# A change to a kernel

A Trainium2 kernel in Tile for eight cores. Each change is traced through the code before it is run; then its result is given, and at the end why.

## The inputs

From the reference program:

~~~python
kernel_name = 'mk_adaln_ffn_d2_seqx_r8_23f270'
~~~

The reference program's inputs, by name, type and shape, before any split over the cores:

~~~text
x: bfloat16 [2, 512, 128]
cond_1024: bfloat16 [2, 128]
mask_Bx1x1xS_ff0: bfloat16 [2, 1, 1, 512]
L0_cond_c_attn_w: bfloat16 [128, 384]
L0_cond_c_attn_b: bfloat16 [384]
L0_cond_c_proj_w: bfloat16 [128, 128]
L0_cond_c_proj_b: bfloat16 [128]
L0_cond_uk_w: bfloat16 [128, 128]
L0_cond_uk_b: bfloat16 [128]
L0_cond_uv_w: bfloat16 [128, 128]
L0_cond_uv_b: bfloat16 [128]
L0_ffn_expert_tokens: bfloat16 [8, 128]
L0_ffn_W1: bfloat16 [8, 128, 512]
L0_ffn_b1: bfloat16 [8, 512]
L0_ffn_W2: bfloat16 [8, 512, 512]
L0_ffn_b2: bfloat16 [8, 512]
L0_ffn_W3: bfloat16 [8, 512, 128]
L0_ffn_b3: bfloat16 [8, 128]
L1_cond_weight: bfloat16 [1, 128, 128, 1]
L1_ffn_gate_w: bfloat16 [128, 8]
L1_ffn_c_fc: bfloat16 [8, 128, 512]
L1_ffn_fc_bias: bfloat16 [8, 1, 512]
L1_ffn_c_proj: bfloat16 [8, 512, 128]
L1_ffn_proj_bias: bfloat16 [8, 1, 128]
~~~

## The kernel

This version passes the check below. Lines that stand in the diff are not repeated here, as marked.

~~~python
import concourse.bass as bass
import concourse.tile as tile
from concourse import mybir
F32 = mybir.dt.float32
BF = mybir.dt.bfloat16
ALU = mybir.AluOpType
AF = mybir.ActivationFunctionType
AX = mybir.AxisListType
NEG = -30000.0
SQ8 = 8.0 ** 0.5
CAP = 320.0
def input_shard_spec():
    return {
        "x": ("core_a", None, None),
        "cond_1024": ("core_a", None),
        "mask_Bx1x1xS_ff0": ("core_a", None, None, None),
        "L0_cond_uk_w": (("core_b", "hbm"), None),
        "L0_cond_uv_w": (("core_b", "hbm"), None),
        "L0_cond_uk_b": (("core_b", "hbm"),),
        "L0_cond_uv_b": (("core_b", "hbm"),),
    }
# ... lines 22 to 28 stand in the diff
    with tc.sbuf_pool(name="c", bufs=1) as cp, tc.sbuf_pool(name="w", bufs=3) as wp, \
            tc.psum_pool(name="ps", bufs=1) as pp:
        def T(shape, dt, name):
            return cp.tile(shape, dt, name=name)
        def S1(shape=(128, 512), dt=F32):
            return pp.tile(list(shape), dt, name="s1", tag="s1", bufs=3)
        def S2(shape=(128, 512), dt=F32):
            return pp.tile(list(shape), dt, name="s2", tag="s2", bufs=2)
        def MM(shape=(128, 512), dt=F32):
            return pp.tile(list(shape), dt, name="mm", tag="mm", bufs=2)
        x_sb = T([128, 4, 128], BF, "x_sb")
# ... lines 40 to 50 stand in the diff
        SP.dma_start(out=ukb, in_=ins["L0_cond_uk_b"][:].unsqueeze(0))
        SP.dma_start(out=uk[:, 1], in_=ins["L0_cond_uv_w"][:, :])
        SP.dma_start(out=uvb, in_=ins["L0_cond_uv_b"][:].unsqueeze(0))
# ... lines 54 to 70 stand in the diff
        POOL.memset(warm[:], 0.0)
        ACT.activation(out=warm[:], in_=warm[:], func=AF.Exp)
        POOL.memset(onesb[:, 0:128], 1.0)
        POOL.affine_select(out=idb[:], in_=onesb[:, 0:128], pattern=[[-1, 128]], compare_op=ALU.is_equal,
                           fill=0.0, base=0, channel_multiplier=1)
# ... lines 76 to 82 stand in the diff
        zer = T([128, 128], BF, "zer")
# ... lines 84 to 94 stand in the diff
        bm = T([128, 4], F32, "bm")
        DVE.memset(bm[:], 0.0)
        for a in range(4):
            DVE.memset(bm[32 * a:32 * a + 32, a:a + 1], 1.0)
        pid = DVE.partition_id()
        jj = pid % 4
        msel = T([128, 4, 4, 32], BF, "msel")
        DVE.memset(msel[:], 0.0)
        Va = T([128, 4, 4, 9], BF, "Va")
        DVE.memset(Va[:], 1.0)
        onef = T([1, 128], F32, "onef")
        DVE.memset(onef[:], 1.0)
        tri = T([128, 128], BF, "tri")
        POOL.affine_select(out=tri[:], in_=zer[:], pattern=[[-1, 128]], compare_op=ALU.is_ge,
                           fill=NEG, base=0, channel_multiplier=1)
        bdv = T([4, 4, 9], BF, "bdv")
        POOL.affine_select(out=bdv[:], in_=onesb[0:4, 0:36].rearrange("p (a d) -> p a d", a=4),
                           pattern=[[-1, 4], [0, 9]], compare_op=ALU.is_equal, fill=0.0, base=0,
# ... lines 113 to 118 stand in the diff
        POOL.dma_start(out=ball[0:8, :], in_=ins["L0_ffn_b1"][:, :])
        POOL.dma_start(out=ball[8:16, :], in_=ins["L0_ffn_b2"][:, :])
        POOL.dma_start(out=ball[16:24, :], in_=ins["L1_ffn_fc_bias"][:, 0, :])
        POOL.dma_start(out=pbr, in_=ins["L0_cond_c_proj_b"][:].unsqueeze(0))
        et = T([8, 128], BF, "et")
        POOL.dma_start(out=et[:], in_=ins["L0_ffn_expert_tokens"][:, :])
        b3 = T([8, 128], BF, "b3")
        POOL.dma_start(out=b3[:], in_=ins["L0_ffn_b3"][:, :])
        w1c = T([128, 128], BF, "w1c")
        POOL.dma_start(out=w1c[:], in_=ins["L1_cond_weight"][0, :, :, 0])
# ... lines 129 to 134 stand in the diff
        fb1 = T([128, 4, 512], BF, "fb1")
        POOL.memset(fb1[:], 0.0)
        POOL.dma_start(out=fb1[0:1], in_=ins["L1_ffn_fc_bias"].rearrange("(e t) o d -> o e t d", t=2)[:, :, 0])
# ... lines 138 to 164 stand in the diff
        def mine(ap):
            return ap.rearrange("p (g a d) -> p g a d", g=4, a=4)[:, bass.ds(jj, 1)].rearrange("p o a d -> p (o a) d")
        keep_warm(4)
        xT = T([128, 512], BF, "xT")
        xt_v = xT.rearrange("p (i k) -> p k i", k=4)
        xa_p, xb_p = S1((128, 2, 128), BF), S2((128, 2, 128), BF)
        for k in range(4):
            PE.transpose((xa_p, xb_p)[k // 2][:, k % 2], x_sb[:, k], idb[:])
        DVE.tensor_copy(out=xt_v[:, 0:2], in_=xa_p[:])
        ACT.copy(out=xt_v[:, 2:4], in_=xb_p[:])
        DVE.tensor_copy(out=wkp[:, :, 1:9], in_=mine(wa[:, 128:256]))
        DVE.tensor_copy(out=ar4[:, 1, :, 1:9], in_=mine(ba[:, 128:256]))
        DVE.tensor_copy(out=ar4[:, 0, :, 1:9], in_=mine(ba[:, 0:128]))
# ... lines 178 to 185 stand in the diff
        bc_p = MM()
        PE.matmul(bc_p[:, 0:1], lhsT=arow[:, 1], rhs=onesb[0:1, 0:1], start=True, stop=True)
        PE.matmul(bc_p[:, 1:2], lhsT=arow[:, 0], rhs=onesb[0:1, 0:1], start=True, stop=True)
        bcol = T([128, 2], F32, "bcol")
# ... lines 190 to 196 stand in the diff
        def kz(a):
            DVE.tensor_scalar(out=KZ[:, a], in0=KT[:], scalar1=bm[:, a:a + 1], scalar2=None, op0=ALU.mult)
        DVE.tensor_scalar(out=KT[:, 0:256], in0=k_p[0][:], scalar1=bcol[:, 0:1], scalar2=None, op0=ALU.add)
        ACT.activation(out=KT[:, 256:512], in_=k_p[1][:], func=AF.Identity, bias=bcol[:, 0:1])
        ACT.activation(out=Q1[:, 384:512], in_=q_p[:, 384:512], func=AF.Identity, bias=bcol[:, 1:2])
        ACT.activation(out=Q1[:, 0:384], in_=q_p[:, 0:384], func=AF.Identity, bias=bcol[:, 1:2])
        kz(0)
        kz(1)
        kz(2)
        m1 = T([128, 4, 4], F32, "m1")
        PT = T([128, 4, 4, 4, 128], BF, "PT")
        PI = T([4, 4, 128], BF, "PI")
        O = T([128, 4, 4, 8], F32, "O")
        OS = T([32, 2, 4, 128], F32, "OS")
        rec = T([128, 4, 4], F32, "rec")
        ic = T([128, 4], BF, "ic")
        kim = T([128, 4], BF, "kim")
        vim = T([4, 4, 9], BF, "vim")
        sim = T([128, 16], F32, "sim")
        UN = {3: [[0], [1], [2], [3]], 2: [[0], [1], [2], [3]], 1: [[0, 1], [2, 3]], 0: [[0, 1, 2, 3]]}
        def qsl(qb):
            return slice(128 * qb, 128 * qb + 128)
        def p1(qb, u):
            w, hs = 128 * (qb + 1), UN[qb][u]
            s_p = S1()
            for i, a in enumerate(hs):
                dg = s_p[:, w * i + w - 128:w * i + w]
                PE.matmul(dg, lhsT=idb[:], rhs=tri[:], start=i == 0, stop=False)
                if qb:
                    PE.matmul(s_p[:, w * i:w * i + w - 128], lhsT=Q1[:, qsl(qb)], rhs=KZ[:, a, 0:w - 128],
                              start=False, stop=False)
                PE.matmul(dg, lhsT=Q1[:, qsl(qb)], rhs=KZ[:, a, qsl(qb)], start=False, stop=i == len(hs) - 1)
            DVE.tensor_reduce(out=m1[:, qb, hs[0]:hs[-1] + 1], in_=s_p[:, 0:w * len(hs)].rearrange("p (h k) -> p h k", k=w),
                              axis=AX.X, op=ALU.max)
        def mx(qb):
            DVE.tensor_tensor(out=msel[:, qb, :, 0:1], in0=m1[:, qb].unsqueeze(2), in1=sim[:, 4 * qb:4 * qb + 4].unsqueeze(2),
                              op=ALU.max)
        q2m, q2s, ops = {}, {}, {}
        def q2(qb):
            mm = q2m[qb] = MM()
            PE.matmul(mm[:, 0:128], lhsT=wqp.rearrange("p a r -> p (a r)"), rhs=xT[:, qsl(qb)], start=True, stop=False)
            PE.matmul(mm[:, 0:128], lhsT=msel[:, qb].rearrange("p a r -> p (a r)"), rhs=idb[:], start=False, stop=True)
            q2s[qb] = wp.tile([128, 128], BF, name="q2")
            if qb > 1:
                ACT.activation(out=q2s[qb][:], in_=mm[:, 0:128], func=AF.Identity, bias=bcol[:, 1:2])
            else:
                DVE.tensor_scalar(out=q2s[qb][:], in0=mm[:, 0:128], scalar1=bcol[:, 1:2], scalar2=None, op0=ALU.add)
        def pi(qb):
            mm = q2m[qb]
            PE.matmul(mm[0:4, 128:256], lhsT=kim[:], rhs=q2s[qb][:], start=True, stop=True)
            ACT.activation(out=PI[:, qb], in_=mm[0:4, 128:256], func=AF.Exp, scale=1.0 / SQ8)
        def p2(qb, u):
            w, hs = 128 * (qb + 1), UN[qb][u]
            s_p = S2()
            for i, a in enumerate(hs):
                for kb in range(qb, -1, -1):
                    dst = s_p[:, w * i + 128 * kb:w * i + 128 * kb + 128]
                    if kb == qb:
                        PE.matmul(dst, lhsT=tri[:], rhs=idb[:], start=i == 0, stop=False)
                    PE.matmul(dst, lhsT=KZ[:, a, qsl(kb)], rhs=q2s[qb][:], start=False,
                              stop=kb == 0 and i == len(hs) - 1)
            ACT.activation(out=PT[:, qb, hs[0]:hs[-1] + 1, 0:qb + 1],
                           in_=s_p[:, 0:w * len(hs)].rearrange("p (h k q) -> p h k q", h=len(hs), q=128),
                           func=AF.Exp, scale=1.0 / SQ8)
        def av(qb):
            mm = ops[qb] = MM()
            PE.matmul(mm[:, 0:36], lhsT=PI[:, qb], rhs=vim.rearrange("p a d -> p (a d)"), start=True, stop=False)
            for a in range(4):
# ... lines 265 to 270 stand in the diff
            DVE.tensor_mul(out=O[:, qb], in0=o3[:, :, 0:8], in1=rec[:, qb].unsqueeze(2).to_broadcast([128, 4, 8]))
        def flip(qb, eng):
            f_p = S1((32, 128))
            PE.transpose(f_p[:], O[:, qb].rearrange("p a d -> p (a d)"), idf[:])
            src = f_p.rearrange("p (i j) -> p j i", j=4).unsqueeze(1).to_broadcast([32, 2, 4, 32])
            if eng is DVE:
                DVE.tensor_copy(out=OS[:, :, :, 32 * qb:32 * qb + 32], in_=src)
            else:
                ACT.copy(out=OS[:, :, :, 32 * qb:32 * qb + 32], in_=src)
        def image_a():
            uT_p = S2((128, 2, 32), BF)
            for t in range(2):
                PE.transpose(uT_p[:, t], uk[:, t], idb[0:32, 0:32])
            ic_p = MM()
            PE.matmul(ic_p[:, 0:4], lhsT=img, rhs=onesb[0:1, 0:4], start=True, stop=True)
            ACT.copy(out=ic[:], in_=ic_p[:, 0:4])
            ACT.copy(out=ukp[:, :, 1:9], in_=uT_p[:, 0].rearrange("p (a d) -> p a d", a=4))
            ACT.copy(out=uvp[:, :, 0:8], in_=uT_p[:, 1].rearrange("p (a d) -> p a d", a=4))
            ACT.copy(out=ar4[:, 2, :, 1:9], in_=ukb.rearrange("p (a d) -> p a d", a=4))
            ACT.copy(out=uvr[:, :, 0:8], in_=uvb.rearrange("p (a d) -> p a d", a=4))
        def image_b():
            mm = MM()
            PE.matmul(mm[:, 4:8], lhsT=ukp.rearrange("p a r -> p (a r)"), rhs=ic[:], start=True, stop=False)
            PE.matmul(mm[:, 4:8], lhsT=arow[:, 2], rhs=onesb[0:1, 0:4], start=False, stop=True)
            PE.matmul(mm[0:4, 8:44], lhsT=ic[:], rhs=uvp.rearrange("p a d -> p (a d)"), start=True, stop=False)
            PE.matmul(mm[0:4, 8:44], lhsT=onesb[0:1, 0:4], rhs=uvr.rearrange("p a d -> p (a d)"), start=False, stop=True)
            DVE.tensor_mul(out=kim[:], in0=mm[:, 4:8], in1=bm[:])
            DVE.tensor_mul(out=vim[:], in0=mm[0:4, 8:44].rearrange("p (a d) -> p a d", a=4), in1=bdv[:])
        def image_c():
            mm = MM()
            for qb in range(4):
                PE.matmul(mm[:, 4 * qb:4 * qb + 4], lhsT=Q1[:, qsl(qb)], rhs=kim[:], start=True, stop=True)
            ACT.copy(out=sim[:], in_=mm[:, 0:16])
        def vproj():
            v_p = S2()
            for k in range(4):
                vv = v_p[:, 32 * k:32 * k + 32]
# ... lines 308 to 332 stand in the diff
        p1(3, 3)
        image_c()
        mx(3)
# ... lines 336 to 440 stand in the diff
            PE.matmul(sc_p[:], lhsT=onef[:], rhs=WE[0:1, 2], start=False, stop=True)
            top = T([128, 8], F32, "top")
            DVE.max(out=top[:], in_=sc_p[:])
            DVE.tensor_scalar(out=w0[:], in0=sc_p[:], scalar1=top[:, 1:2], scalar2=0.5, op0=ALU.is_ge, op1=ALU.mult)
        def gate_c():
            w0T_p = MM((8, 128))
            PE.transpose(w0T_p[:], w0[:], idf[:])
            w0T = T([8, 128], BF, "w0T")
            DVE.tensor_copy(out=w0T[:], in_=w0T_p[:])
            xb_p = MM((128, 128))
            PE.matmul(xb_p[:], lhsT=w0T[:], rhs=b3[:], start=True, stop=False)
            PE.matmul(xb_p[:], lhsT=xTo[:], rhs=idb[:], start=False, stop=True)
            DVE.tensor_copy(out=acc[:], in_=xb_p[:])
        xTo = T([128, 128], BF, "xTo")
        DVE.tensor_copy(out=xTo[:], in_=xt_v[:, bass.ds(jj, 1)].rearrange("p j i -> p (j i)"))
        def hidden(p, brow, name):
            tmp = wp.tile([128, 4, 128], F32, name="tmp")
            DVE.tensor_add(out=tmp[:], in0=p[:], in1=bT[:, brow].unsqueeze(2).to_broadcast([128, 4, 128]))
            h = wp.tile([128, 4, 128], BF, name=name)
# ... lines 460 to 478 stand in the diff
                PE.matmul(y_p[:], lhsT=h2s[e][:, k], rhs=W3[:, e, k], start=k == 0, stop=k == 3)
            if e >= 6:
                DVE.scalar_tensor_tensor(out=acc[:], in0=y_p[:], scalar=w0[:, e:e + 1], in1=acc[:],
                                         op0=ALU.mult, op1=ALU.add)
            else:
                yw = wp.tile([128, 128], F32, name="yw")
                ACT.activation(out=yw[:], in_=y_p[:], func=AF.Identity, scale=w0[:, e:e + 1])
# ... lines 486 to 492 stand in the diff
        mid0(1)
        gate_c()
        down0(0)
        up0(3)
        MAT = T([128, 2, 4, 128], BF, "MAT")
        for e in range(2, 8):
            mid0(e)
# ... lines 500 to 507 stand in the diff
                wmT = T([128, 128], F32, "wmT")
                ACT.copy(out=wmT[:], in_=wmT_p[:])
            if e == 5:
                DVE.tensor_scalar(out=MAT[:, 0], in0=tbl[:, bass.ds(3 - jj, 4)], scalar1=sel[:, 0:1], scalar2=sel[:, 1:2],
                                  op0=ALU.mult, op1=ALU.add)
                DVE.tensor_scalar(out=MAT[:, 1], in0=tbl[:, bass.ds(3 - jj, 4)], scalar1=sel[:, 1:2], scalar2=None,
                                  op0=ALU.mult)
            if e == 7:
                gb = [S1((128, 4, 128)), S1((128, 4, 128))]
                for t in range(2):
                    for c in range(4):
# ... lines 519 to 532 stand in the diff
            if e % 2 == 0:
                if g_p is None:
                    g_p = S1((128, 4, 128))
                    for c in range(4):
                        PE.matmul(g_p[:, c], lhsT=fb1[:, e // 2].rearrange("o (m c) -> o c m", c=4)[:, c],
                                  rhs=e0[:], start=c == 0, stop=False)
                for c in range(4):
                    PE.matmul(g_p[:, c], lhsT=f1v[:, c], rhs=xcb[:], start=False, stop=c == 3)
                gs[e] = wp.tile([128, 4, 128], BF, name="h1")
                ACT.activation(out=gs[e][:], in_=g_p[:], func=AF.Gelu)
            else:
                g_p = S1((128, 4, 128))
# ... lines 545 to 553 stand in the diff
            y1 = y1s[pair][:, 0 if first else 1]
            y1s[e, "y"] = y1
            PE.matmul(y1, lhsT=e0[:], rhs=pb1[:, e], start=True, stop=False)
# ... lines 557 to 562 stand in the diff
        DVE.max(out=tp1[:], in_=lg_p[:])
        M = T([128, 16], BF, "M")
        DVE.tensor_scalar(out=M[:, 0:8], in0=lg_p[:], scalar1=tp1[:, 0:1], scalar2=None, op0=ALU.is_ge)
        DVE.scalar_tensor_tensor(out=M[:, 8:16], in0=lg_p[:], scalar=tp1[:, 1:2], in1=M[:, 0:8],
                                 op0=ALU.is_ge, op1=ALU.subtract)
        G = T([128, 8, 16], BF, "G")
        with tc.collective(replica_groups=[list(range(8))], shared_outs=[G[:]], sems=1) as cc:
# ... lines 570 to 628 stand in the diff
            inc = cc.remote_dma_broadcast_einops(ev[:], fin[:], remote_sem=recv, repeat="R p f -> S p R f")
            cc.wait_inc(recv, inc, acquire=[ev[:]])
        SP.dma_start(out=outs[0].rearrange("b (i j) d -> i b (j d)", j=4),
                     in_=ev.rearrange("p (b j) d -> p b (j d)", b=2))
~~~

## The check

Each version is built for the chip and then run in the instruction-level simulator with its race detector on. The run must end, and the outputs must be finite and agree with the reference within bounds. A version can fail by a data race, a semaphore race, a deadlock, NaN or inf, wrong values, a read of memory that it has not written, or a refusal by the build. The simulator fills memory that was never written with NaN and refuses most reads of bytes that still belong to an earlier tile. Tile gives a tile its slot at its first write; tiles of one tag take their slots in the order in which the code first writes them, while other ready work may be reordered; a deadlock over slots is found when the kernel is built. The race detector takes semaphore waits and drains, with what follows from them, as order. Queue order serves between TensorE's matmuls and transposes, except in the row-tile case below; on another engine it does not order a compute instruction's write after an earlier compute instruction's read, whatever the distance. It also counts as data races, when nothing orders them, two engines on one PSUM bank and 32-partition quadrant, reads included; two matmuls from different row tiles of one tiling mode into one bank and quadrant; and two Pool instructions in which different Q7 cores both read or both write the same 16 partitions, the cores being counted from each operand's start partition. A wait on an engine's compute instruction covers its earlier compute instructions. Most reads of SBUF or PSUM bytes last written under another tensor's name are refused, padding included.

## Change 1, to the kernel above

~~~diff
--- before.py
+++ after.py
@@ -22,7 +22,7 @@
 def kernel(tc, ins, outs):
     nc = tc.nc
     with tc.manual_schedule(engines={mybir.EngineType.PE, mybir.EngineType.Activation, mybir.EngineType.DVE,
-                                    mybir.EngineType.Pool}):
+                                    mybir.EngineType.Pool, mybir.EngineType.SP}):
         _kernel(tc, nc, ins, outs)
 def _kernel(tc, nc, ins, outs):
     PE, ACT, DVE, POOL, SP = nc.tensor, nc.scalar, nc.vector, nc.gpsimd, nc.sync
@@ -40,11 +40,13 @@
         SP.dma_start(out=x_sb[:], in_=ins["x"][0].rearrange("(p k) d -> p k d", k=4))
         wa = T([128, 384], BF, "wa")
         SP.dma_start(out=wa[:], in_=ins["L0_cond_c_attn_w"][:, :])
-        rows = T([1, 1408], BF, "rows")
+        rows = T([1, 896], BF, "rows")
+        mrow = T([128, 512], BF, "mrow")
+        DVE.memset(mrow[:], 0.0)
         ba, img, ukb, uvb = rows[:, 0:384], rows[:, 384:512], rows[:, 512:544], rows[:, 544:576]
-        pbr, mrow = rows[:, 768:896], rows[:, 896:1408]
+        pbr = rows[:, 768:896]
         SP.dma_start(out=ba, in_=ins["L0_cond_c_attn_b"][:].unsqueeze(0))
-        SP.dma_start(out=mrow, in_=ins["mask_Bx1x1xS_ff0"][0, 0])
+        SP.dma_start(out=mrow[0:1], in_=ins["mask_Bx1x1xS_ff0"][0, 0])
         SP.dma_start(out=img, in_=ins["cond_1024"][:, :])
         uk = T([32, 2, 128], BF, "uk")
         SP.dma_start(out=uk[:, 0], in_=ins["L0_cond_uk_w"][:, :])
@@ -54,17 +56,16 @@
         W1 = T([128, 8, 512], BF, "W1")
         W2 = T([128, 8, 4, 512], BF, "W2")
         W3 = T([128, 8, 4, 128], BF, "W3")
-        for e in range(8):
+        def load0(e):
             SP.dma_start(out=W1[:, e], in_=ins["L0_ffn_W1"][e])
             w2 = ins["L0_ffn_W2"][e].rearrange("(p k) n -> p k n", k=4)
             SP.dma_start(out=W2[:, e, 0:2], in_=w2[:, 0:2])
             SP.dma_start(out=W2[:, e, 2:4], in_=w2[:, 2:4])
             SP.dma_start(out=W3[:, e], in_=ins["L0_ffn_W3"][e].rearrange("(p k) n -> p k n", k=4))
+        for e in range(6):
+            load0(e)
         F1 = T([128, 8, 512], BF, "F1")
         F2 = T([128, 8, 4, 128], BF, "F2")
-        for e in range(8):
-            SP.dma_start(out=F1[:, e], in_=ins["L1_ffn_c_fc"][e])
-            SP.dma_start(out=F2[:, e], in_=ins["L1_ffn_c_proj"][e].rearrange("(p k) n -> p k n", k=4))
         onesb = T([128, 512], BF, "onesb")
         idb = T([128, 128], BF, "idb")
         warm = T([1, 8], F32, "warm")
@@ -76,7 +77,8 @@
         DVE.memset(onesb[:, 128:512], 1.0)
         wqp = T([128, 4, 32], BF, "wqp")
         wkp = T([128, 4, 32], BF, "wkp")
-        arow = T([1, 4, 128], BF, "arow")
+        arow = T([1, 3, 128], BF, "arow")
+        am = T([128, 4, 32], BF, "am")
         ukp = T([128, 4, 32], BF, "ukp")
         uvp = T([128, 4, 9], BF, "uvp")
         uvr = T([1, 4, 9], BF, "uvr")
@@ -84,11 +86,12 @@
         DVE.memset(wqp[:], 0.0)
         DVE.memset(wkp[:], 0.0)
         DVE.memset(arow[:], 0.0)
+        DVE.memset(am[:], 0.0)
         DVE.memset(zer[:], 0.0)
         ar4 = arow.rearrange("o t (a r) -> o t a r", a=4)
         DVE.memset(ar4[:, 0, :, 9:10], 1.0)
         DVE.memset(ar4[:, 1:3, :, 0:1], -1.0)
-        DVE.memset(ar4[:, 3, :, 9:10], SQ8)
+        DVE.memset(am[0:1, :, 9:10], SQ8)
         DVE.memset(ukp[:], 0.0)
         DVE.memset(uvp[:], 0.0)
         DVE.memset(uvr[:], 1.0)
@@ -113,6 +116,17 @@
                            channel_multiplier=1)
         idf = T([128, 128], F32, "idf")
         POOL.tensor_copy(out=idf[:], in_=idb[:])
+        cst = T([128, 3, 8], F32, "cst")
+        POOL.memset(cst[:], 0.0)
+        POOL.memset(cst[:, 0, 4:8], 1.0)
+        POOL.memset(cst[:, 1, 0:4], 1.0)
+        POOL.memset(cst[0:64, 2, 4:8], 1.0)
+        POOL.memset(cst[64:128, 2, 0:4], 1.0)
+        perm = T([128, 2, 2, 64], BF, "perm")
+        for u in range(2):
+            for d in range(2):
+                POOL.tensor_copy(out=perm[:, u, d].rearrange("q (g p) -> q g p", g=4),
+                                 in_=idb.rearrange("q (g u p) -> q g u p", g=4, u=2)[:, :, u])
         wpj = T([128, 128], BF, "wpj")
         POOL.dma_start(out=wpj[:], in_=ins["L0_cond_c_proj_w"][:, :])
         ball = T([24, 512], BF, "ball")
@@ -129,6 +143,16 @@
         gw = T([128, 8], BF, "gw")
         POOL.dma_start(out=gw[:], in_=ins["L1_ffn_gate_w"][:, :])
         gwf = T([128, 8], F32, "gwf")
+        wm = T([128, 128], F32, "wm")
+        tbl = T([128, 7, 128], BF, "tbl")
+        ob3 = onesb[:, 0:384].rearrange("p (t i) -> p t i", t=3)
+        POOL.affine_select(out=tbl[:, 0:3], in_=ob3, pattern=[[0, 3], [1, 128]], compare_op=ALU.is_ge,
+                           fill=0.0, base=0, channel_multiplier=-1)
+        POOL.affine_select(out=tbl[:, 3:7], in_=onesb.rearrange("p (t i) -> p t i", t=4), pattern=[[0, 4], [1, 128]],
+                           compare_op=ALU.is_gt, fill=0.0, base=0, channel_multiplier=-1)
+        mh = T([128, 1], F32, "mh")
+        POOL.memset(mh[:], -0.5)
+        POOL.tensor_copy(out=gwf[:], in_=gw[:])
         pb1 = T([128, 8, 128], BF, "pb1")
         POOL.memset(pb1[:], 0.0)
         POOL.dma_start(out=pb1[0:1], in_=ins["L1_ffn_proj_bias"].rearrange("e o d -> o e d"))
@@ -138,27 +162,8 @@
         e0 = T([128, 128], BF, "e0")
         POOL.memset(e0[:], 0.0)
         POOL.memset(e0[0:1], 1.0)
-        tbl = T([128, 7, 128], BF, "tbl")
-        ob3 = onesb[:, 0:384].rearrange("p (t i) -> p t i", t=3)
-        POOL.affine_select(out=tbl[:, 0:3], in_=ob3, pattern=[[0, 3], [1, 128]], compare_op=ALU.is_ge,
-                           fill=0.0, base=0, channel_multiplier=-1)
-        POOL.affine_select(out=tbl[:, 3:7], in_=onesb.rearrange("p (t i) -> p t i", t=4), pattern=[[0, 4], [1, 128]],
-                           compare_op=ALU.is_gt, fill=0.0, base=0, channel_multiplier=-1)
-        cst = T([128, 3, 8], F32, "cst")
-        POOL.memset(cst[:], 0.0)
-        POOL.memset(cst[:, 0, 4:8], 1.0)
-        POOL.memset(cst[:, 1, 0:4], 1.0)
-        POOL.memset(cst[0:64, 2, 4:8], 1.0)
-        POOL.memset(cst[64:128, 2, 0:4], 1.0)
-        perm = T([128, 2, 2, 64], BF, "perm")
-        for u in range(2):
-            for d in range(2):
-                POOL.tensor_copy(out=perm[:, u, d].rearrange("q (g p) -> q g p", g=4),
-                                 in_=idb.rearrange("q (g u p) -> q g u p", g=4, u=2)[:, :, u])
-        mh = T([128, 1], F32, "mh")
-        POOL.memset(mh[:], -0.5)
-        POOL.tensor_copy(out=gwf[:], in_=gw[:])
         dum = pp.tile([128, 512], F32, name="dum", tag="dum", bufs=1)
+        sel = T([128, 3], F32, "sel")
         def keep_warm(n, cols=512):
             for _ in range(n):
                 PE.matmul(dum[:, 0:cols], lhsT=onesb[:, 0:128], rhs=onesb[:, 0:cols], start=True, stop=True)
@@ -178,8 +183,8 @@
         DVE.tensor_copy(out=wqp[:, :, 1:9], in_=mine(wa[:, 0:128]))
         k_p = [S1((128, 256)), S2((128, 256))]
         for t in range(2):
-            PE.matmul(k_p[t][:], lhsT=arow[:, 3], rhs=mrow[:, 256 * t:256 * t + 256], start=True, stop=False)
-        keep_warm(1, 256)
+            PE.matmul(k_p[t][:], lhsT=am.rearrange("p a r -> p (a r)"), rhs=mrow[:, 256 * t:256 * t + 256], start=True, stop=False)
+        keep_warm(2, 256)
         for t in range(2):
             PE.matmul(k_p[t][:], lhsT=wkp.rearrange("p a r -> p (a r)"), rhs=xT[:, 256 * t:256 * t + 256],
                       start=False, stop=True)
@@ -190,7 +195,8 @@
         DVE.tensor_copy(out=bcol[:], in_=bc_p[:, 0:2])
         q_p = S1()
         PE.matmul(q_p[:], lhsT=wqp.rearrange("p a r -> p (a r)"), rhs=xT[:], start=True, stop=True)
-        keep_warm(3)
+        keep_warm(5, 256)
+        DVE.tensor_copy(out=sel[:].unsqueeze(2), in_=cst[:, :, bass.ds(7 - pid, 1)])
         Q1 = T([128, 512], BF, "Q1")
         KT = T([128, 512], BF, "KT")
         KZ = T([128, 4, 512], BF, "KZ")
@@ -265,6 +271,21 @@
                 for kb in range(qb + 1):
                     PE.matmul(mm[:, 9 * a:9 * a + 9], lhsT=PT[:, qb, a, kb], rhs=Va[:, kb, a],
                               start=False, stop=kb == qb and a == 3)
+        def av10():
+            mm = MM()
+            for qb in (1, 0):
+                c0 = 36 * qb
+                PE.matmul(mm[:, c0:c0 + 36], lhsT=PI[:, qb], rhs=vim.rearrange("p a d -> p (a d)"),
+                          start=qb == 1, stop=False)
+                for a in range(4):
+                    for kb in range(qb + 1):
+                        PE.matmul(mm[:, c0 + 9 * a:c0 + 9 * a + 9], lhsT=PT[:, qb, a, kb], rhs=Va[:, kb, a],
+                                  start=False, stop=kb == qb and a == 3 and qb == 0)
+            o3 = mm[:, 0:72].rearrange("p (q a d) -> p (q a) d", q=2, a=4)
+            r3 = rec[:, 0:2].rearrange("p q a -> p (q a)").unsqueeze(2)
+            DVE.reciprocal(out=r3, in_=o3[:, :, 8:9])
+            DVE.tensor_mul(out=O[:, 0:2].rearrange("p q a d -> p (q a) d"), in0=o3[:, :, 0:8],
+                           in1=r3.to_broadcast([128, 8, 8]))
         def norm(qb):
             o3 = ops[qb][:, 0:36].rearrange("p (a d) -> p a d", a=4)
             DVE.reciprocal(out=rec[:, qb].unsqueeze(2), in_=o3[:, :, 8:9])
@@ -308,25 +329,58 @@
                 PE.matmul(vv, lhsT=xT[:, qsl(k)], rhs=wv.rearrange("p a d -> p (a d)"), start=True, stop=False)
                 PE.matmul(vv, lhsT=onesb[0:1, 0:128], rhs=bv.rearrange("p a d -> p (a d)"), start=False, stop=True)
             ACT.copy(out=Va[:, :, :, 0:8], in_=v_p[:, 0:128].rearrange("p (k a d) -> p k a d", k=4, d=8))
-        sel = T([128, 3], F32, "sel")
         wpu = T([128, 2, 128], BF, "wpu")
-        wm = T([128, 128], F32, "wm")
-        late = {}
+        bT = T([128, 24, 4], F32, "bT")
+        etT = T([128, 8], F32, "etT")
+        pcol = T([128, 1], F32, "pcol")
+        wT = T([128, 2, 128], F32, "wT")
+        WE = T([128, 3, 8], F32, "WE")
+        sq = T([128, 128], F32, "sq")
+        ssq = T([128, 1], F32, "ssq")
+        dn = T([128, 1], F32, "dn")
         def late_a():
-            late["w"] = S1((128, 2, 128))
+            w_p = S2((128, 2, 128))
             for u in range(2):
-                PE.matmul(late["w"][:, u], lhsT=perm[:, u].rearrange("q d r -> q (d r)"), rhs=wpj[:], start=True, stop=True)
-            DVE.tensor_copy(out=sel[:].unsqueeze(2), in_=cst[:, :, bass.ds(7 - pid, 1)])
-            DVE.tensor_scalar(out=wpu[:], in0=late["w"][:], scalar1=sel[:, 2:3], scalar2=None, op0=ALU.mult)
+                PE.matmul(w_p[:, u], lhsT=perm[:, u].rearrange("q d r -> q (d r)"), rhs=wpj[:], start=True, stop=True)
+            ACT.activation(out=wpu[:], in_=w_p[:], func=AF.Identity, scale=sel[:, 2:3])
         def late_b():
-            ib_p = S1((128, 128))
-            PE.matmul(ib_p[:], lhsT=onesb[0:1, 0:128], rhs=img, start=True, stop=True)
-            DVE.scalar_tensor_tensor(out=wm[:], in0=ib_p[:], scalar=128.0 ** -0.5, in1=w1c[:], op0=ALU.mult, op1=ALU.mult)
+            bT_p = S2((128, 4, 24), BF)
+            for c in range(4):
+                PE.transpose(bT_p[:, c], ball.rearrange("r (p c) -> r c p", c=4)[:, c], idb[0:24, 0:24])
+            ACT.copy(out=bT.rearrange("p r c -> p c r"), in_=bT_p[:])
+        def late_c():
+            ib_p = S2((128, 256))
+            PE.matmul(ib_p[:, 0:128], lhsT=onesb[0:1, 0:128], rhs=img, start=True, stop=True)
+            PE.matmul(ib_p[:, 128:129], lhsT=pbr, rhs=onesb[0:1, 0:1], start=True, stop=True)
+            ACT.activation(out=wm[:], in_=ib_p[:, 0:128], func=AF.Identity, scale=128.0 ** -0.5)
+            ACT.copy(out=pcol[:], in_=ib_p[:, 128:129])
+        def late_d():
+            etT_p = S2((128, 8), BF)
+            PE.transpose(etT_p[:], et[:], idb[0:8, 0:8])
+            ACT.copy(out=etT[:], in_=etT_p[:])
+            wT_p = S2((128, 2, 128), BF)
+            for u in range(2):
+                PE.transpose(wT_p[:, u], wpu[:, u], idb[:])
+            ACT.copy(out=wT[:], in_=wT_p[:])
+        def gate_a():
+            we_p = S2((128, 3, 8))
+            for u in range(2):
+                PE.matmul(we_p[:, u], lhsT=wT[:, u], rhs=etT[:], start=True, stop=True)
+            PE.matmul(we_p[0:1, 2], lhsT=pcol[:], rhs=etT[:], start=True, stop=True)
+            ACT.copy(out=WE[:, 0:2], in_=we_p[:, 0:2])
+            ACT.copy(out=WE[0:1, 2], in_=we_p[0:1, 2])
+        def mix_norm():
+            POOL.tensor_mul(out=wm[:], in0=wm[:], in1=w1c[:])
+            ACT.activation(out=sq[:], in_=wm[:], func=AF.Square, accum_out=ssq[:])
+            POOL.tensor_scalar(out=ssq[:], in0=ssq[:], scalar1=1e-8, scalar2=None, op0=ALU.add)
+            POOL.tensor_tensor(out=dn[:], in0=ssq[:], in1=mh[:], op=ALU.pow)
+            POOL.tensor_scalar(out=wm[:], in0=wm[:], scalar1=dn[:], scalar2=None, op0=ALU.mult)
         wv = T([128, 4, 8], BF, "wv")
         bv = T([1, 4, 8], BF, "bv")
         p1(3, 0)
+        keep_warm(1, 256)
+        p1(3, 1)
         image_a()
-        p1(3, 1)
         kz(3)
         p1(3, 2)
         image_b()
@@ -336,105 +390,75 @@
         DVE.tensor_copy(out=wv[:], in_=mine(wa[:, 256:384]))
         DVE.tensor_copy(out=bv[:], in_=mine(ba[:, 256:384]))
         p1(2, 0)
+        late_a()
         p1(2, 1)
         q2(3)
+        vproj()
         p1(2, 2)
-        vproj()
-        p1(2, 3)
-        mx(2)
         pi(3)
         p2(3, 0)
         p2(3, 1)
+        p1(2, 3)
+        mx(2)
+        p2(3, 2)
         p1(1, 0)
-        p2(3, 2)
+        q2(2)
+        p2(3, 3)
         p1(1, 1)
         mx(1)
-        q2(2)
-        p2(3, 3)
         pi(2)
+        p2(2, 0)
         p1(0, 0)
         mx(0)
-        p2(2, 0)
+        q2(1)
         p2(2, 1)
-        q2(1)
+        av(3)
         p2(2, 2)
+        norm(3)
+        q2(0)
         pi(1)
-        q2(0)
         p2(2, 3)
-        av(3)
-        norm(3)
+        flip(3, DVE)
         p2(1, 0)
-        flip(3, DVE)
+        p2(1, 1)
         pi(0)
-        p2(1, 1)
-        late_a()
         p2(0, 0)
         av(2)
         norm(2)
-        late_b()
+        av10()
         flip(2, DVE)
-        av(1)
-        norm(1)
-        keep_warm(2)
-        av(0)
-        norm(0)
         flip(1, DVE)
         flip(0, ACT)
-        keep_warm(1)
         OX = T([128, 2, 128], F32, "OX")
         with tc.collective(replica_groups=[list(range(8))], shared_outs=[OX[:]], sems=1) as cc:
             (recv,) = cc.sems
             inc = cc.remote_dma_broadcast_einops(OX[:], OS.rearrange("p b j i -> p (b j) i"), remote_sem=recv,
                                                  rearrange="R (u p) S i -> S (R p) u i", sizes={"u": 2, "p": 16})
             cc.wait_inc(recv, inc, acquire=[OX[:]])
-        def gate_a():
-            we_p = MM((128, 3, 8))
-            for u in range(2):
-                PE.matmul(we_p[:, u], lhsT=wT[:, u], rhs=etT[:], start=True, stop=True)
-            PE.matmul(we_p[0:1, 2], lhsT=pcol[:], rhs=etT[:], start=True, stop=True)
-            WE = T([128, 3, 8], F32, "WE")
-            ACT.copy(out=WE[:, 0:2], in_=we_p[:, 0:2])
-            ACT.copy(out=WE[0:1, 2], in_=we_p[0:1, 2])
-            return WE
         ACT.activation(out=warm[0:1, :], in_=PI[0:1, 0, 0:8], func=AF.Gelu)
-        bT_p = S2((128, 4, 24), BF)
-        for c in range(4):
-            PE.transpose(bT_p[:, c], ball.rearrange("r (p c) -> r c p", c=4)[:, c], idb[0:24, 0:24])
-        bT = T([128, 24, 4], F32, "bT")
-        ACT.copy(out=bT.rearrange("p r c -> p c r"), in_=bT_p[:])
-        ssq = T([128, 1], F32, "ssq")
-        sq = T([128, 128], F32, "sq")
-        ACT.activation(out=sq[:], in_=wm[:], func=AF.Square, accum_out=ssq[:])
-        POOL.tensor_scalar(out=ssq[:], in0=ssq[:], scalar1=1e-8, scalar2=None, op0=ALU.add)
-        dn = T([128, 1], F32, "dn")
-        POOL.tensor_tensor(out=dn[:], in0=ssq[:], in1=mh[:], op=ALU.pow)
-        etT_p = S2((128, 8), BF)
-        PE.transpose(etT_p[:], et[:], idb[0:8, 0:8])
-        etT = T([128, 8], F32, "etT")
-        ACT.copy(out=etT[:], in_=etT_p[:])
-        pc_p = S2((128, 1))
-        PE.matmul(pc_p[:], lhsT=pbr, rhs=onesb[0:1, 0:1], start=True, stop=True)
-        pcol = T([128, 1], F32, "pcol")
-        ACT.copy(out=pcol[:], in_=pc_p[:])
-        wT_p = S1((128, 2, 128), BF)
-        for u in range(2):
-            PE.transpose(wT_p[:, u], wpu[:, u], idb[:])
-        wT = T([128, 2, 128], F32, "wT")
-        ACT.copy(out=wT[:], in_=wT_p[:])
-        keep_warm(1)
-        WE = gate_a()
-        keep_warm(2)
+        late_b()
+        late_c()
+        late_d()
+        gate_a()
+        mix_norm()
+        keep_warm(3)
         aT_p = S1((128, 128))
         PE.matmul(aT_p[:], lhsT=pbr, rhs=onesb[0:1, 0:128], start=True, stop=False)
         OXb = T([128, 2, 128], BF, "OXb")
         DVE.tensor_copy(out=OXb[:], in_=OX[:])
+        DVE.tensor_copy(out=W1[0:1, 6, 0:1], in_=OX[0:1, 0, 0:1])
+        for e in (6, 7):
+            load0(e)
+        for e in range(8):
+            SP.dma_start(out=F1[:, e], in_=ins["L1_ffn_c_fc"][e])
+            SP.dma_start(out=F2[:, e], in_=ins["L1_ffn_c_proj"][e].rearrange("(p k) n -> p k n", k=4))
         for u in range(2):
             PE.matmul(aT_p[:], lhsT=wpu[:, u], rhs=OXb[:, u], start=False, stop=u == 1)
         aTb = T([128, 128], BF, "aTb")
         DVE.tensor_copy(out=aTb[:], in_=aT_p[:])
         acc = T([128, 128], F32, "acc")
         w0 = T([128, 8], F32, "w0")
-        def gate_b(WE):
+        def gate_b():
             sc_p = MM((128, 8))
             for u in range(2):
                 PE.matmul(sc_p[:], lhsT=OX[:, u], rhs=WE[:, u], start=u == 0, stop=False)
@@ -460,19 +484,28 @@
             ACT.activation(out=h[:], in_=tmp[:], func=AF.Gelu)
             return h
         h1s, h2s = {}, {}
+        def halves(tiles, brow, name):
+            h = wp.tile([128, 4, 128], BF, name=name)
+            for t in range(2):
+                c = slice(2 * t, 2 * t + 2)
+                tmp = wp.tile([128, 2, 128], F32, name="tmph")
+                DVE.tensor_add(out=tmp[:], in0=tiles[t][:], in1=bT[:, brow, c].unsqueeze(2).to_broadcast([128, 2, 128]))
+                ACT.activation(out=h[:, c], in_=tmp[:], func=AF.Gelu)
+            return h
         def up0(e):
-            h1_p = S1((128, 4, 128))
+            h1_p = [S1((128, 2, 128)), S1((128, 2, 128))] if e == 0 else S1((128, 4, 128))
             w1v = W1[:, e].rearrange("p (m c) -> p c m", c=4)
             for c in range(4):
-                PE.matmul(h1_p[:, c], lhsT=w1v[:, c], rhs=aTb[:], start=True, stop=True)
-            h1s[e] = hidden(h1_p, e, "h1")
+                PE.matmul(h1_p[c // 2][:, c % 2] if e == 0 else h1_p[:, c], lhsT=w1v[:, c], rhs=aTb[:], start=True, stop=True)
+            h1s[e] = (halves if e == 0 else hidden)(h1_p, e, "h1")
         def mid0(e):
-            h2_p = S2((128, 4, 128))
+            h2_p = [S2((128, 2, 128)), S2((128, 2, 128))] if e == 7 else S2((128, 4, 128))
             w2v = W2[:, e].rearrange("p k (m c) -> p k c m", c=4)
             for c in range(4):
                 for k in range(4):
-                    PE.matmul(h2_p[:, c], lhsT=w2v[:, k, c], rhs=h1s[e][:, k], start=k == 0, stop=k == 3)
-            h2s[e] = hidden(h2_p, 8 + e, "h2")
+                    PE.matmul(h2_p[c // 2][:, c % 2] if e == 7 else h2_p[:, c], lhsT=w2v[:, k, c], rhs=h1s[e][:, k],
+                              start=k == 0, stop=k == 3)
+            h2s[e] = (halves if e == 7 else hidden)(h2_p, 8 + e, "h2")
         def down0(e):
             y_p = MM((128, 128))
             for k in range(4):
@@ -486,7 +519,7 @@
                 POOL.tensor_add(out=acc[:], in0=acc[:], in1=yw[:])
         up0(0)
         up0(1)
-        gate_b(WE)
+        gate_b()
         keep_warm(2)
         mid0(0)
         up0(2)
@@ -500,8 +533,6 @@
             down0(e - 1)
             if e + 2 < 8:
                 up0(e + 2)
-            if e == 2:
-                POOL.tensor_scalar(out=wm[:], in0=wm[:], scalar1=dn[:], scalar2=None, op0=ALU.mult)
             if e == 3:
                 wmT_p = MM((128, 128))
                 PE.transpose(wmT_p[:], wm[:], idf[:])
@@ -519,14 +550,14 @@
                         PE.matmul(gb[t][:, c], lhsT=fb1[:, t].rearrange("o (m c) -> o c m", c=4)[:, c],
                                   rhs=e0[:], start=c == 0, stop=False)
         down0(7)
-        keep_warm(5, 256)
+        keep_warm(3, 256)
         xc_p = MM((128, 128))
         PE.matmul(xc_p[:], lhsT=acc[:], rhs=wmT[:], start=True, stop=True)
         xcb = T([128, 128], BF, "xcb")
         DVE.tensor_copy(out=xcb[:], in_=xc_p[:])
         xcf = T([128, 128], F32, "xcf")
         ACT.copy(out=xcf[:], in_=xc_p[:])
-        keep_warm(3, 256)
+        keep_warm(2, 256)
         gs, y1s = {}, {}
         def up1(e, g_p=None):
             f1v = F1[:, e].rearrange("p (m c) -> p c m", c=4)
@@ -545,9 +576,9 @@
                 for c in range(4):
                     PE.matmul(g_p[:, c], lhsT=f1v[:, c], rhs=xcb[:], start=True, stop=True)
                 gs[e] = hidden(g_p, 16 + e, "h1")
-        def down1(e, pair):
+        def down1(e, pair, bank=None):
             if pair not in y1s:
-                y1s[pair] = S2((128, 2, 128))
+                y1s[pair] = S2((128, 2, 128)) if bank is None else bank[:, 0:256].rearrange("p (t d) -> p t d", t=2)
                 first = True
             else:
                 first = False
@@ -557,6 +588,7 @@
             for k in range(4):
                 PE.matmul(y1, lhsT=gs[e][:, k], rhs=F2[:, e, k], start=False, stop=k == 3)
         up1(0, gb[0])
+        up1(2, gb[1])
         lg_p = MM((128, 8))
         PE.matmul(lg_p[:], lhsT=xcf[:], rhs=gwf[:], start=True, stop=True)
         tp1 = T([128, 8], F32, "tp1")
@@ -570,59 +602,57 @@
             (recv,) = cc.sems
             inc = cc.remote_dma_broadcast_einops(G[:], M[:], remote_sem=recv, repeat="R p f -> S p R f")
             cc.wait_inc(recv, inc, acquire=[G[:]])
-        up1(2, gb[1])
+        dv = T([128, 1], F32, "dv")
+        th = T([128, 1], F32, "th")
+        pr = T([128, 2], F32, "pr")
+        A = T([128, 2, 8], F32, "A")
+        Wt = T([128, 16], F32, "Wt")
+        Wc = T([128, 8], F32, "Wc")
+        fin = T([128, 128], BF, "fin")
+        accb = T([128, 128], F32, "accb")
+        def comb(e, dst=None, first=False):
+            if first:
+                DVE.tensor_scalar(out=accb[:], in0=y1s[e, "y"], scalar1=Wc[:, e:e + 1], scalar2=None, op0=ALU.mult)
+            else:
+                src = accb if dst is accb else acc
+                DVE.scalar_tensor_tensor(out=(dst or acc)[:], in0=y1s[e, "y"], scalar=Wc[:, e:e + 1],
+                                         in1=src[:], op0=ALU.mult, op1=ALU.add)
+        up1(4)
+        DVE.tensor_sub(out=dv[:], in0=tp1[:, 1:2], in1=tp1[:, 0:1])
         up1(1)
-        dv = T([128, 1], F32, "dv")
-        DVE.tensor_sub(out=dv[:], in0=tp1[:, 1:2], in1=tp1[:, 0:1])
-        th = T([128, 1], F32, "th")
+        down1(0, 0)
         ACT.activation(out=th[:], in_=dv[:], func=AF.Tanh, scale=0.5)
-        down1(0, 0)
+        down1(2, 0)
+        up1(6)
         up1(3)
-        down1(2, 0)
-        pr = T([128, 2], F32, "pr")
+        down1(4, 1)
         DVE.tensor_scalar(out=pr[:, 0:1], in0=th[:], scalar1=-0.5, scalar2=0.5, op0=ALU.mult, op1=ALU.add)
         DVE.tensor_scalar(out=pr[:, 1:2], in0=th[:], scalar1=0.5, scalar2=0.5, op0=ALU.mult, op1=ALU.add)
-        A = T([128, 2, 8], F32, "A")
         DVE.tensor_mul(out=A[:], in0=M.rearrange("p (k e) -> p k e", k=2), in1=pr[:].unsqueeze(2).to_broadcast([128, 2, 8]))
-        up1(4)
+        up1(5)
         down1(1, 1)
         r_p = MM((128, 16))
         for r in range(8):
             PE.matmul(r_p[:], lhsT=MAT[:, r // 4, r % 4], rhs=G[:, r], start=r == 0, stop=False)
         for r in range(8):
             PE.matmul(r_p[:, 8:16], lhsT=onesb[:, 0:128], rhs=G[:, r, 0:8], start=False, stop=r == 7)
-        Wt = T([128, 16], F32, "Wt")
         DVE.scalar_tensor_tensor(out=Wt[:], in0=r_p[:], scalar=CAP, in1=A.rearrange("p k e -> p (k e)"),
                                  op0=ALU.is_lt, op1=ALU.mult)
-        Wc = T([128, 8], F32, "Wc")
         DVE.tensor_add(out=Wc[:], in0=Wt[:, 0:8], in1=Wt[:, 8:16])
-        fin = T([128, 128], BF, "fin")
-        accb = T([128, 128], F32, "accb")
-        def comb(e, last=False):
-            DVE.scalar_tensor_tensor(out=fin[:] if last else acc[:], in0=y1s[e, "y"], scalar=Wc[:, e:e + 1],
-                                     in1=acc[:], op0=ALU.mult, op1=ALU.add)
-        def comb_p(e, first=False):
-            yw = accb if first else wp.tile([128, 128], F32, name="yw")
-            ACT.activation(out=yw[:], in_=y1s[e, "y"], func=AF.Identity, scale=Wc[:, e:e + 1])
-            if not first:
-                POOL.tensor_add(out=accb[:], in0=accb[:], in1=yw[:])
-        up1(5)
-        comb_p(0, True)
-        comb_p(2)
-        down1(3, 1)
-        up1(6)
-        comb(1)
         up1(7)
-        comb(3)
-        down1(4, 2)
-        down1(5, 2)
-        down1(6, 3)
-        comb_p(4)
-        comb(5)
+        down1(6, 2, dum)
+        down1(3, 2, dum)
+        comb(0)
+        comb(2, None, True)
+        comb(4)
+        comb(1, accb)
+        down1(5, 3)
+        comb(6)
+        comb(3, accb)
         down1(7, 3)
         DVE.tensor_add(out=acc[:], in0=acc[:], in1=accb[:])
-        comb(6)
-        comb(7, True)
+        comb(5)
+        comb(7, fin)
         ev = T([128, 8, 128], BF, "ev")
         with tc.collective(replica_groups=[list(range(8))], shared_outs=[ev[:]], sems=1) as cc:
             (recv,) = cc.sems
~~~

### Trace

1. Hunks in diff order.
 - SP joins `manual_schedule`.
 - `rows` shrinks to 896 columns; `mrow` becomes its own zeroed [128,512] tile.
 - `load0` runs for e 0..5; the loads of experts 6, 7 and of F1/F2 move behind the attention collective.
 - `arow` loses row 3, replaced by `am` [128,4,32].
 - `cst`, `perm`, `tbl`, `mh`, `gwf` and `wm` move earlier on Pool.
 - The `k_p` mask matmul becomes K=128; `sel` is copied earlier.
 - `av10` merges av(1) and av(0).
 - `late_a..d`, `gate_a` and `mix_norm` use S2 and ACT.
 - The attention order changes.
 - `W1[0:1, 6, 0:1]` gets a dummy write from OX.
 - `halves` splits up0(0) over two S1 tiles and mid0(7) over two S2 tiles.
 - Layer 1 is reordered, `down1` may use `dum`, and `comb` has new accumulators.

2. mrow and am. Does K=128 read unwritten rows? `DVE.memset(mrow[:], 0.0)` fills all 128 rows before `SP.dma_start(out=mrow[0:1]...)`, and Tile orders that overlap. `DVE.memset(am[:], 0.0)` precedes `am[0:1, :, 9:10]` = SQ8. Rows 1..127 contribute 0*0 and row 0 gives the old product. The printed uses of `rows` end at 896, and `arow` is indexed 0, 1, 2 only. Shapes [128,128] and [128,256] are legal.

3. SP order. Could a load stand behind something that needs it? Everything attention reads is issued before the six `load0` calls. Loads 6 and 7 wait for `DVE.tensor_copy(out=W1[0:1, 6, 0:1], in_=OX[0:1, 0, 0:1])`, which waits for the OX collective. OX needs x, wa, the rows, uk and Pool-loaded data, all issued earlier, so there is no cycle. The DMA then overwrites the whole of W1[:, 6], so the dummy value does not survive. up0(6), the first reader, comes later.

4. Moved Pool work. `tbl` reads onesb, whose column ranges are written by Pool and DVE above. `gwf` follows the gw DMA. Q7 cores: `cst[64:128, 2, 4:8]`-style writes start at partition 64, so core 0 serves partitions 64-79 there, while `POOL.memset(cst[:])` used core 4. Exactly, `cst[64:128, 2, 0:4]` overlaps bytes of that full memset, which is a dependency Tile tracks with a wait. The new `POOL.tensor_mul(out=wm[:], in0=wm[:], in1=w1c[:])` has all operands at partition 0 in SBUF, which is legal for GpSimd.

5. sel and late_a. Who writes `sel` before ACT takes it as scale? The DVE copy after `keep_warm(5, 256)` reads `cst`, complete on Pool by then through a wait. `w_p` is one S2 tile of 1 KiB, and ACT evacuates it with a float32 pointer scale. The product equals the old DVE one.

6. MM slots (two) in the new order. q2(3) holds a slot to pi(3), q2(2) to pi(2). With pi(3) done, q2(2) and then q2(1) find slots, and av(3) takes the one pi(2) gave back. Then `q2(0)` asks while q2(1) is still live, because `pi(1)` stands after q2(0) on PE. Does it hang? `norm(3)` precedes q2(0) and frees av(3)'s tile; its DVE predecessors are mx(0) and q2(1)'s scalar add, neither needing q2(0). Slots come from a free pool, so q2(0) takes av(3)'s slot. Strict rotation would have closed a cycle, so this is the tightest slot in the change. Afterwards pi(1) and pi(0) free theirs before av(2) and av10.

7. Order of attention operands. mx(2) precedes q2(2), mx(1) precedes q2(1), mx(0) precedes q2(0). vproj follows the `wv`, `bv` copies and precedes av(3). pi(1), pi(0), p2(1,*) and p2(0,0) all precede av10. The "q2" tag has three buffers; q2s[0] reuses q2s[3]'s, last read by p2(3,3), earlier on PE.

8. av10 by hand. The first matmul, qb=1 into columns 36:72, has start=True and clears the bank's bits in all quadrants. The matmul PI[:,0] into 0:36 has start=False on clear bits and overwrites; the V matmuls then add. The Trainium skill's PSUM page names this idiom, start on the first matmul only with disjoint columns. `o3` is [128,8,9], `r3` [128,8,1], output [128,8,8]; counts agree. One PSUM input per DVE instruction.

9. late_b..d, gate_a. ib_p columns 0:128 and 128:129 are two closed groups; the second start clears bits, not data. WE's partition 0 is written at index 2 and read only as `WE[0:1, 2]`. pcol, etT and wT are written by ACT before gate_a. `gate_b()` is called without an argument to match. mix_norm preserves ib·w1c/sqrt(128), and wm is finished before the e == 3 transpose.

10. halves. up0(0) takes two S1 slots beside aT_p, three in all; up0(1) gets aT_p's after the aTb copy, already issued on DVE. mid0(7) takes both S2 slots, freed by mid0(5) and mid0(6) adds. `bT[:, brow, c]` is [128,2], broadcast to [128,2,128]. `tmph` adds 3 KiB, small.

11. "h1" has three buffers. up1(0), up1(2), up1(4) fill them; gs[1]'s Gelu needs a fourth. Is that a cycle? The Gelu waits for down1(0,0), which follows up1(1)'s matmuls on PE; those need only an S1 slot, freed by gs[0]'s Gelu. So PE proceeds. Later: gs6 follows down1(2), gs3 follows down1(4), gs5 follows down1(1), gs7 follows down1(6). Each releasing down1 needs an older gs on ACT, so no cycle arises. S1 releases follow the same older Gelus or DVE adds. Tanh sits behind gs1 on ACT and only delays pr.

12. S2 and dum. Pairs 0 and 1 hold the two S2 slots; pair 2 uses dum; pair 3 needs pair 0 freed. `comb(0)` and `comb(2, None, True)` stand before `down1(5, 3)`, and Wc needs r_p, whose matmuls are before up1(7). In dum the last keep_warm is earlier on PE, down1(6) starts anew at 0:128, then down1(3) at 128:256 starts after that group closed. comb reads wait for the bank.

13. Sum. acc takes 0, 4, 6; accb takes 2, 1, 3; they merge, then 5 into acc and 7 into `fin`. Each expert appears once. accb is written by comb(2) before comb(1, accb). `(dst or acc)` rests on a tile being truthy, which the printed code does not settle but gives no sign against.

14. Weighing. No fault was found that is certain or schedule-dependent. The riskiest new access is q2(0)'s MM tile, closed by `norm(3)` standing before `q2(0)` with a free-pool slot choice; next is the dum reuse, closed by PE order and the waits on reads. The version is expected to pass; if it fails, a slot deadlock is likeliest.

Verdict before the run: it passes the check (chance of passing: 81 in 100).

### Result

The version passed the check.

## Why change 1 passed

A near version read memory that it had not written, or went out of bounds:

~~~text
concourse.bass_interp.WorkerFailure: Worker process crashed during simulation: 1 (exit code 1), 2 (exit code 1), 3 (exit code 1), 4 (exit code 1), 5 (exit code 1), 6 (exit code 1), 7 (exit code 1), 8 (exit code 1)
Worker 1 raised RuntimeError: Attempt to read data for sbuf tensor wm_225 (id: 43) accessed memory that's uninitialized
(The other workers' errors are in this exception's `raised`, and on stderr.)
~~~

From that version to this one:

~~~diff
--- before.py
+++ after.py
@@ -154,5 +154,4 @@
         POOL.memset(mh[:], -0.5)
         POOL.tensor_copy(out=gwf[:], in_=gw[:])
-        POOL.tensor_mul(out=wm[:], in0=wm[:], in1=w1c[:])
         pb1 = T([128, 8, 128], BF, "pb1")
         POOL.memset(pb1[:], 0.0)
@@ -372,4 +371,5 @@
             ACT.copy(out=WE[0:1, 2], in_=we_p[0:1, 2])
         def mix_norm():
+            POOL.tensor_mul(out=wm[:], in0=wm[:], in1=w1c[:])
             ACT.activation(out=sq[:], in_=wm[:], func=AF.Square, accum_out=ssq[:])
             POOL.tensor_scalar(out=ssq[:], in0=ssq[:], scalar1=1e-8, scalar2=None, op0=ALU.add)
~~~

The place where the near version broke is the product on `wm`. Change 1 makes `late_c` write it as a plain scaled copy, `ACT.activation(out=wm[:], in_=ib_p[:, 0:128], func=AF.Identity, scale=128.0 ** -0.5)`, and multiplies by `w1c` in a separate Pool instruction that reads `wm` in place. Both lines work only in that order.

In this version `POOL.tensor_mul(out=wm[:], in0=wm[:], in1=w1c[:])` opens `mix_norm`, which is called after `late_c()`. It therefore reads bytes that ACT has written under the same name, and Tile has an earlier write to order the read after.

The near version had that line in the Pool setup, after the `gwf` copy. No printed line writes `wm` before it there. Tile orders accesses as the code writes them, so the later ACT write cannot serve an earlier read. Its message names exactly this: "Attempt to read data for sbuf tensor wm_225 (id: 43) accessed memory that's uninitialized". The shown error is worker 1's; all eight workers crashed, and the same cause in the others is likely. The rule that never-written memory may as a rule not be read comes from the check and the message.

On a chip. No chip run of this version is shown, and a pass in the simulator leaves that open.

The trace in hindsight. The forecast was right, but the trace did not single out the access that the near version breaks. Step 4 checked only that the operands of the `wm` multiply start at partition 0 and lie in SBUF; step 9 said `mix_norm` preserves the product, without naming `late_c` as the earlier writer.

Step 1 is false in "mix_norm use S2 and ACT": `mix_norm` takes no PSUM tile and issues four Pool instructions and one on ACT. Its list of what moves earlier on Pool is loose on `wm`: only the declaration of `wm` moves into the setup, and the Pool instructions on it stand in `mix_norm`. Step 4 first names a slice, `cst[64:128, 2, 4:8]`, that no printed line names; the slice it gives next, `cst[64:128, 2, 0:4]`, is the right one.

Step 6 rested on slots coming from a free pool and step 13 on `(dst or acc)` treating a tile as true; the pass settles the second in this build and agrees with the first. The recounts of steps 8 and 10 to 13 agree with the code.

To carry over. When a fused multiply is split into a plain write and a later in-place multiply, check that the multiply stands after the first write of that tile in program order, not with the setup code of its engine.
